# A change to a kernel

A Trainium2 kernel in raw Bass. Each change is traced through the code before it is run; then its result is given, and at the end why.

## The inputs

From the reference program:

~~~python
kernel_name = 'mk_conv_seq_d4_conv_nhwc128_f08b39'
~~~

The reference program's inputs, by name, type and shape:

~~~text
x: float32 [4, 64, 64, 128]
L0_conv_W1: float32 [3, 3, 128, 128]
L0_conv_b1: float32 [128]
L0_conv_W2: float32 [3, 3, 128, 256]
L0_conv_b2: float32 [256]
L0_conv_Wq: float32 [128, 4]
L0_conv_bq: float32 [4]
L0_conv_Wk: float32 [128, 4]
L0_conv_bk: float32 [4]
L0_conv_Wv: float32 [128, 16]
L0_conv_bv: float32 [16]
L0_conv_W3: float32 [128, 128]
L0_conv_b3: float32 [128]
L1_conv_gamma: float32 [1]
L2_conv_W_left: float32 [128, 128]
L2_conv_b_left: float32 [128]
L2_conv_W_right: float32 [128, 128]
L2_conv_b_right: float32 [128]
L2_conv_W_gate: float32 [128, 128]
L2_conv_b_gate: float32 [128]
L2_conv_W_eq: float32 [128, 128]
L2_conv_b_eq: float32 [128]
L2_conv_W_out: float32 [128, 128]
L2_conv_b_out: float32 [128]
L2_conv_ln_scale: float32 [128]
L2_conv_ln_bias: float32 [128]
L3_conv_gamma: float32 [1]
~~~

## The kernel

This version passes the check below. Parts that the changes do not touch are left out, as marked.

~~~python
import numpy as np
import concourse.bass as bass
from concourse import mybir
from contextlib import ExitStack
F32 = mybir.dt.float32
F32R = mybir.dt.float32r
BF16 = mybir.dt.bfloat16
ALU = mybir.AluOpType
ACT = mybir.ActivationFunctionType
AX = mybir.AxisListType
B, H, W, C = 4, 64, 64, 128
N = H * W
P = 128
DQK, DV, HEADS = 4, 16, 8
CHUNK = 512
# ... lines 16 to 18 left out
TILES = CHUNK // P
# ... lines 20 to 25 left out
R = 2
# ... lines 27 to 29 left out
KT = NPOS // P
IHALF = NPOS // 2
G32 = 32
KSLOTS = 10
VSLOTS = 10
# ... lines 35 to 41 left out
def pairs_before(g):
    return sum(pairs(i) for i in range(max(0, g)))
# ... lines 44 to 60 left out
RD_AT = {6: 0, 20: 1}
OUT_AT = 14
def needs_below(g):
    return g + 1 if lc(g) < CHUNKS - 1 else g
LAYERS = [(1, 0), (1, 1), (3, 0), (3, 1), (1, 2), (1, 3), (3, 2), (3, 3)]
NL = len(LAYERS)
PER = 2 * KT
# ... lines 68 to 78 stand in the diff
    return LAYERS[y][1]
def hosted(y):
    return batch(y - 1) if 1 <= y < NL and LAYERS[y - 1][0] == 1 else None
def tile_of(n):
    ih, k = n // KT % 2, n % KT
    return n // PER, ih, SECOND[k] if ih else BLOCKS[0][k // TILES] * TILES + k % TILES
def behind(y, js):
    return PER * y + KT + max(SECOND.index(j) for j in js) + 1
def first_layer(b):
    return LAYERS.index((1, b))
def block_of(n, q):
    y, ih, j = tile_of(n)
    return j // TILES, 2 * ih + q
def turned(n, q):
    a, b = block_of(n, q)
    return TURNED.index((b, a)) if (a, b) in MIRRORED and (b, a) in TURNED else None
def on_tensor(n):
    return None in (turned(n, 0), turned(n, 1))
def energies_upto(n):
# ... lines 98 to 117 stand in the diff
        items += [("ra", hosted(y), 0)] if t == 5 else [("rb", hosted(y), 0)] if t == 6 else []
        if t in OUT_STEP:
            items.append(("oo", hosted(y), OUT_STEP.index(t)))
        if t - 1 in L2_START:
            items.append(("lg", hosted(y), L2_START.index(t - 1)))
    return items
def turns_last(n):
    y, t = divmod(n, PER)
    items = []
    if y >= 1 and t == 2:
# ... lines 128 to 135 stand in the diff
    for n in range(NT + 3):
        order += ([("e", 0, n)] if n < NT and on_tensor(n) else []) + turns_first(n) + turns_last(n)
    return order
ORDER = pair_slots()
PAIR = {item: 2 * (n % 2) for n, item in enumerate(ORDER)}
BEFORE = {item: ORDER[n - 2] if n >= 2 else None for n, item in enumerate(ORDER)}
def build_program(nc, x, W1, b1, W2, b2, Wq, bq, Wk, bk, Wv, bv, W3, b3, gamma1,
# ... lines 143 to 145 left out
    with ctx:
# ... lines 147 to 153 left out
        ident = keep("ident", [P, P])
        half = keep("half", [P, KT])
# ... lines 156 to 160 left out
        zsum = keep("zsum", [P, 3, KT])
        with ExitStack() as one:
# ... lines 163 to 168 left out
            xin = sa("xin", [P, 4, TILES, C])
# ... lines 170 to 186 left out
            vaug = sa("vaug", [P, VSLOTS * TILES, G32])
            prob = sa("prob", [P, 4, 2, CHUNK])
            obuf = sa("obuf", [P, 4, TILES, C])
            atth, attl = sa("atth", [P, CHUNK], F32R), sa("attl", [P, CHUNK], F32R)
            mxh, mxl = sa("mxh", [P, MC], F32R), sa("mxl", [P, MC], F32R)
            mstat = sa("mstat", [P, TILES, P])
            mpart = sa("mpart", [P, TILES, CHUNKS])
            mneg = sa("mneg", [P, 2, TILES])
            mnegh = sa("mnegh", [P, TILES], F32R)
            rden = sa("rden_a", [P, TILES])
        with ExitStack() as two:
# ... lines 198 to 202 left out
            xn = sb("xn", [P, 4, CHUNK])
            square = sb("square", [P, 2, 2 * P])
            d2, rd, gz = sb("d2", [P, KT]), sb("rd", [P, KT]), sb("gz", [P, KT])
# ... lines 206 to 210 left out
            pexp = sb("pexp", [P, 2, IHALF])
            stash = sb("stash", [P, 4, CHUNK])
# ... lines 213 to 216 left out
        psum = ctx.enter_context(nc.psum_tensor("psum", [P, 8, CHUNK], F32))
        XNH, XNL = [xn_planes[:, i * N:(i + 1) * N].rearrange("p (r n) -> p r n", r=R) for i in range(2)]
        QTh, QTl = [t_planes[:, i * N:(i + 1) * N].rearrange("p (k i) -> p k i", i=2 * P) for i in range(2)]
        Ph = pg[:, 0:2 * IHALF].rearrange("p (a n) -> p a n", a=2)
# ... lines 221 to 227 stand in the diff
        c1_bank = {0: bT, 1: bT + 1, 2: bP}
        xt_bank = {0: bA, 1: bB, 2: bC, 3: bS, 4: bS + 1}
        w_loaded = sem("w_loaded")
        w1_loaded, w2_loaded = sem("w1_loaded"), sem("w2_loaded")
        pool_set, dve_set, act_set = sem("pool_set"), sem("dve_set"), sem("act_set")
        out_sent = sem("out_sent")
        mirror_sent = [sem(f"mirror_sent{i}") for i in range(len(TURNED))]
        xt_loaded = [sem(f"xt_loaded{i}") for i in range(2)]
        names_a = """pads x_transposed elu_min elu_exp elu_read xeh_ready xe_ready c1_mm c1h_ready c1_ready
            gate_mm value_mm th_ready ah_ready c3_ready c3h_ready c3l_ready qk_mm tq_ready tk_ready q_ready k_ready
# ... lines 238 to 244 stand in the diff
        x_loaded = [sem(f"x_loaded{i}") for i in range(4)]
        xres_loaded = [sem(f"xres_loaded{i}") for i in range(4)]
        y0_stored = [sem(f"y0_stored{i}") for i in range(4)]
        stage2 = prob[:, :, :, :].rearrange("p a b n -> p (a b n)")[:, 0:TAPS * 2 * C].rearrange("p (t o) -> p t o", o=2 * C)
# ... lines 249 to 257 left out
        def pixels(t, g):
            b, c = divmod(g, CHUNKS)
            return t[b].rearrange("r w c -> (r w) c").rearrange("(k t p) c -> k p t c", t=TILES, p=P)[c]
# ... lines 261 to 264 left out
        def _(sp):
            n = 0
            def load(dst, src):
                nonlocal n
                sp.dma_start(dst, src).then_inc(w_loaded, 16)
                n += 16
            def load_x(g):
                if g >= 4:
                    sp.wait_ge(S["x_transposed"], g - 3)
                sp.dma_start(xin[:, g % 4], pixels(x, g)).then_inc(x_loaded[g % 4], 16)
            def load_residual(g):
                if g >= 4:
                    sp.wait_ge(y0_stored[g % 4], 16 * (g // 4))
                else:
                    sp.wait_ge(dve_set, DVE_SET)
                sp.dma_start(obuf[:, g % 4], pixels(x, g)).then_inc(xres_loaded[g % 4], 16)
            def store_chunk(g):
                sp.wait_ge(S["o_ready"], g + 1)
                sp.dma_start(pixels(y0, g), obuf[:, g % 4]).then_inc(y0_stored[g % 4], 16)
            load_x(0)
            load_x(1)
            sp.dma_start(stage1, W1.rearrange("a b i o -> i (a b) o")).then_inc(w1_loaded, 16)
            for g in range(2, 5):
                load_x(g)
            sp.dma_start(stage2, W2.rearrange("a b i o -> i (a b) o")).then_inc(w2_loaded, 16)
            sp.wait_ge(pool_set, POOL_CLEARED)
# ... lines 291 to 308 left out
            load(bv_rep[:], bass.AP(tensor=bv.tensor, offset=bv.offset, ap=[[0, P], [0, TILES], [1, DV]]))
# ... lines 310 to 315 left out
            def load_batch(b):
                src = y0[b].rearrange("c (h r) k -> r c h k", r=R)
                for r1 in range(R):
                    sp.dma_start(XTb[b % 2][r1:P:R, :].rearrange("p (h k) -> p h k", k=C), src[r1]).then_inc(xt_loaded[b % 2], 16)
            for s in range(NG + 3):
                if s == NG - 2:
                    sp.wait_ge(S["c1_mm"], NG)
# ... lines 323 to 327 left out
                    load_residual(s)
                if chunk_ok(s - 3):
                    store_chunk(s - 3)
            for i in range(4):
# ... lines 332 to 342 stand in the diff
                    sp.wait_ge(mirror_sent[1], TURNED_STEP * (y + 1))
                for u in range(4):
                    for a in range(4):
                        src = staged(y, k)[a * SQ:(a + 1) * SQ].rearrange("p t (k n) -> p (t k) n", n=P)[:, :, u * SQ:(u + 1) * SQ]
                        dst = to[u * SQ:(u + 1) * SQ].rearrange("p t (k n) -> p (t k) n", n=P)[:, :, a * SQ:(a + 1) * SQ]
                        sp.dma_start(dst, src).then_inc(mirror_sent[k], 16)
            def send(y, groups):
                b = batch(y)
                ob = out[b].rearrange("c (g h r) k -> g r c h k", r=R, h=8)
                for g in groups:
                    sp.wait_ge(S["x_pool"], 4 * y + g + 1)
                    sp.wait_ge(S["x_dve"], 4 * y + g + 1)
                    for r1 in range(R):
                        src = XTb[b % 2][r1:P:R, g * 8 * C:(g + 1) * 8 * C].rearrange("p (h k) -> p h k", k=C)
                        sp.dma_start(ob[g, r1], src).then_inc(out_sent, 16)
            sent = 0
            for y in range(NL + 1):
                if y >= 1 and LAYERS[y - 1][0] == 3:
                    send(y - 1, range(2, 4))
                    sent += 1
                    if batch(y - 1) + 2 < B:
                        sp.wait_ge(out_sent, OUT_SENT * sent)
                        load_batch(batch(y - 1) + 2)
                if y < NL:
                    for k in range(len(TURNED)):
# ... lines 368 to 370 left out
            sp.wait_ge(out_sent, OUT_SENT * B)
        @block.tensor
        def _(pe):
            mm, tr = nc.tensor.matmul, nc.tensor.transpose
# ... lines 375 to 378 left out
            def spread(o, v):
                for k in range(TILES):
                    last = tr(o[:, k * P:(k + 1) * P], v[:, k:k + 1].to_broadcast([P, P]), ident[:])
                return last
            def transpose_x(g):
# ... lines 384 to 386 left out
                bank = xt_bank.get(g, bA)
                for t in range(TILES):
                    last = tr(psum[:, bank, t * P:(t + 1) * P], xin[:, g % 4, t, :], ident[:])
                last.then_inc(S["x_transposed"], 1)
            def conv1_tap(g, tap):
                bank = c1_bank.get(g, bA)
# ... lines 393 to 400 left out
                last = three(psum[:, bank, :], w1h[:, tap, :], w1l[:, tap, :],
# ... lines 402 to 404 left out
            def conv2_tap(g, tap, gate):
                bank = bB if gate else bC
# ... lines 407 to 417 left out
                last = three(psum[:, bank, :], w2h[:, tap, o:o + C], w2l[:, tap, o:o + C],
# ... lines 419 to 427 left out
            def project_values(g):
# ... lines 429 to 431 left out
                for t in range(TILES):
                    last = mm(psum[:, bB, t * G32:(t + 1) * G32], c3[:, t * P:(t + 1) * P], wv32[:], start=True, stop=True)
                last.then_inc(S["v_mm"], 1)
            def transpose_c3(g):
                pe.wait_ge(S["k_ready"], g + 1)
                for t in range(TILES):
                    last = tr(psum[:, bC, t * P:(t + 1) * P], c3[:, t * P:(t + 1) * P], ident[:])
                last.then_inc(S["ct_mm"], 1)
            def max_rows(g):
                pe.wait_ge(S["m_ready"], g + 1)
                pe.wait_ge(S["s_drained"], pairs_before(g + 1))
                for t in range(TILES):
                    last = tr(psum[:, bS, t * P:(t + 1) * P], mstat[:, t, :], ident[:])
# ... lines 445 to 458 left out
            def score_pair(g, i):
                tp, kc = divmod(i, lc(g) + 1)
                key = g - lc(g) + kc
                bank = max_bank(g, i)
                diag = kc == lc(g)
                width = 2 * (tp + 1) * P if diag else CHUNK
                for a in range(2):
                    t = 2 * tp + a
                    rows_ = slice(a * G32, (a + 1) * G32)
                    last = mm(psum[:, bank + a, 0:width], qop[rows_, g % 3, t * P:(t + 1) * P], kop[rows_, kslot(key), 0:width],
# ... lines 469 to 471 left out
            def score_mask(g, i):
                tp, kc = divmod(i, lc(g) + 1)
                if kc == lc(g):
                    for a in range(2):
                        t = 2 * tp + a
                        width = 2 * (tp + 1) * P
                        last = mm(psum[:, max_bank(g, i) + a, t * P:width], identb[:], mask_q[:, 0:width - t * P], start=False, stop=True, skip_group_check=True)
# ... lines 479 to 487 left out
            def exp_pair(g, i):
# ... lines 489 to 492 left out
                for a in range(2):
                    rows_ = slice((2 + a) * G32, (3 + a) * G32)
                    last = mm(psum[:, exp_bank(g, i) + a, w0:], kop[rows_, kslot(key), (t0 + a) * P:(t0 + a + 1) * P], qop[rows_, g % 3, w0:],
                              start=True, stop=True)
                if not diag:
                    last.then_inc(S["t_filled"], 1)
            def exp_mask(g, i):
                if i // 2 == lc(g):
                    t0 = 2 * (i % 2)
                    w0 = first_query(g, i)
                    for a in range(2):
                        end = (t0 + a + 1) * P
                        last = mm(psum[:, exp_bank(g, i) + a, w0:end], identb[:], mask_k[:, 4 * P - (end - w0):4 * P], start=False, stop=True, skip_group_check=True)
                    last.then_inc(S["t_filled"], 1)
            def attend(g, n):
# ... lines 508 to 514 left out
                for q in range(4):
                    w0 = first_query(g, 2 * n + q // 2)
                    last = mm(psum[q * G32:(q + 1) * G32, bP, w0:], vaug[:, (key % VSLOTS) * TILES + q, :], prob[:, (e + q // 2) % 4, q % 2, w0:],
                              start=n == 0, stop=n >= lc(g) - q // 2, tile_position=(0, q * G32), skip_group_check=w0 > 0)
                last.then_inc(S["pv_done"], 1)
            def attention_out(g):
# ... lines 521 to 528 left out
                for t in range(TILES):
                    o = psum[:, out_bank(g) + t // 2, (t % 2) * MC:(t % 2 + 1) * MC]
                    ts_ = slice(t * P, (t + 1) * P)
                    mm(o, atth[:, ts_], mxh[:], start=True, stop=False)
                    mm(o, attl[:, ts_], mxh[:], start=False, stop=False)
                    last = mm(o, atth[:, ts_], mxl[:], start=False, stop=True)
                last.then_inc(S["mh_mm"], 1)
            def pair_free(item):
                kind, y, i = BEFORE[item] or (None, 0, 0)
                if kind == "e":
                    pe.wait_ge(S["p_ready"], i + 1)
# ... lines 540 to 546 stand in the diff
                    pe.wait_ge(S["rs_ready"], 3 * y + 1)
                elif kind == "rb":
                    pe.wait_ge(S["rs_ready"], 3 * y + 3)
                elif kind == "pt":
                    pe.wait_ge(S["tl2_ready"], GROUPS * y + i + 1)
                elif kind == "lg":
                    pe.wait_ge(S["u_ready"], GROUPS * y + i + 1)
                    pe.wait_ge(S["sg_ready"], GROUPS * y + i + 1)
                elif kind == "oo":
# ... lines 556 to 560 left out
            def positions(y, kk, bank):
                b = batch(y)
                if LAYERS[y][0] == 1:
                    pe.wait_ge(xt_loaded[b % 2], 32 * (b // 2 + 1))
                else:
                    pe.wait_ge(S["ln_ready"], GROUPS * b + kk + 1)
                for k in range(2):
                    for r2 in range(R):
# ... lines 569 to 577 stand in the diff
                    spread(psum[:, pair + q, :], gz[:, 8 * i + 4 * q:8 * i + 4 * q + 4]).then_inc(S["zrow_mm"], 1)
            def row_sums(b, pair):
                pe.wait_ge(S["xs_ready"], 4 * (b + 1))
                for q in range(4):
                    last = mm(psum[:, pair, 0:H], xpart[:, q, :], rowpair[:], start=q == 0, stop=q == 3)
                last.then_inc(S["ra_mm"], 1)
# ... lines 584 to 586 left out
            def pair_transposed(b, g, pair):
                q = g // 2
                pe.wait_ge(S["x_pool"], 4 * first_layer(b) + q + 1)
                pe.wait_ge(S["x_dve"], 4 * first_layer(b) + q + 1)
                for h in range(H2G):
                    last = tr(psum[:, pair, h * P:(h + 1) * P], XTb[b % 2][:, (H2G * g + h) * C:(H2G * g + h + 1) * C], ident[:])
                last.then_inc(S["p_mm"], 1)
# ... lines 594 to 598 left out
            def outputs(b, k, pair):
                if k >= 1:
                    pe.wait_ge(S["ot_ready"], GROUPS * b + k)
                    for h in range(H2G):
                        last = tr(psum[:, pair + 1, h * P:(h + 1) * P], oT[:, h * P:(h + 1) * P], ident[:])
                    last.then_inc(S["ot_mm"], 1)
# ... lines 605 to 608 left out
            def turn(item):
                kind, y, i = item
                pair = pair_free(item)
                if kind == "qt":
                    positions(y, 2 * i, pair)
                    positions(y, 2 * i + 1, pair + 1)
                elif kind == "rd":
                    inverse_norms(y, i, pair)
                elif kind == "z":
                    scales(y, i, pair)
                elif kind == "ra":
                    row_sums(y, pair)
                elif kind == "rb":
                    right_sums(y, pair)
                elif kind == "pt":
                    pair_transposed(y, i, pair)
                elif kind == "lg":
                    left_and_gate(y, i, pair)
                elif kind == "oo":
                    outputs(y, i, pair)
            def energy(n):
                y, ih, j = tile_of(n)
                if not on_tensor(n):
                    return
# ... lines 633 to 648 stand in the diff
                                     XNH[:, r, i0:i0 + CHUNK], XNL[:, r, i0:i0 + CHUNK], r == 0, r == 1)
                last.then_inc(S["e_mm"], 1)
            def apply(n):
                y, ih, j = tile_of(n)
                if ih == 0 and j % 2 == 0:
                    pe.wait_ge(S["qtl_ready"], 8 * y + j // 2 + 1)
                pe.wait_ge(S["ph_ready"], n + 1)
                pe.wait_ge(S["pl_ready"], n + 1)
                k = n % KT
                if k == 0 and n > 0:
                    pe.wait_ge(S["stash_act"], 2 * (2 * y + ih))
                    pe.wait_ge(S["stash_dve"], 2 * (2 * y + ih))
                for r2 in range(R):
                    for q in range(2):
                        i0 = q * CHUNK
                        last = three(psum[:, 4 + 2 * r2 + q, :], QTh[:, j, r2 * P:(r2 + 1) * P], QTl[:, j, r2 * P:(r2 + 1) * P],
                                     Ph[:, n % 2, i0:i0 + CHUNK], Pl[:, n % 2, i0:i0 + CHUNK], k == 0, k == KT - 1)
                last.then_inc(S["ap_mm"], 1)
# ... lines 667 to 678 left out
            for s in range(NG + 2):
                cm, ce, cy = s - 1, s - 2, s - 3
                for u in range(STEPS):
# ... lines 682 to 691 left out
                    if s < NG:
                        if u < 2 * TAPS:
                            conv2_tap(s, u % TAPS, u < TAPS)
                        elif s + 3 < NG:
                            conv1_tap(s + 3, u - 2 * TAPS)
                    if s == NG and u in QT_AT:
                        if QT_AT[u] == 0:
                            pe.wait_ge(S["ct_done"], NG)
                        else:
                            pe.wait_ge(S["qtl_ready"], QT_AT[u])
                        positions(0, QT_AT[u], bC)
# ... lines 703 to 711 stand in the diff
                    for i in share(s, u):
                        score, exps = chunk_ok(cm) and i < pairs(cm), chunk_ok(ce) and i < pairs(ce)
                        if score:
                            score_free(cm, i)
                        if exps:
# ... lines 717 to 737 left out
            pe.wait_ge(S["xn_ready"], 8)
            for n in range(NT + 3):
                if n < NT:
# ... lines 741 to 745 left out
                for item in turns_first(n):
# ... lines 747 to 754 left out
        def _(act):
            a = nc.scalar.activation
            def elu_exp(g):
                act.wait_ge(S["elu_min"], g + 1)
                e = elu_at(g)
                a(e, e, ACT.Exp).then_inc(S["elu_exp"], 1)
            def elu_at(g):
                return {2: th[:, :], 3: ah[:, :], 4: c3[:, :]}.get(g, ebuf[:, g % 2, :]) if g < 5 else ebuf[:, g % 2, :]
            def elu_high(g):
                act.wait_ge(S["elu_read"], g + 1)
                a(image(xeh, g), rows(elu_at(g)), ACT.Copy).then_inc(S["xeh_ready"], 1)
# ... lines 766 to 768 left out
            def attention_high(g):
# ... lines 770 to 772 left out
                a(atth[:], psum[:, bP, :], ACT.Copy).then_inc(S["att_h"], 1)
            def exp_pair(g, i):
# ... lines 775 to 779 left out
                a(prob[:, e % 4, :, w0:], psum[:, exp_bank(g, i):exp_bank(g, i) + 2, w0:], ACT.Exp).then_inc(S["exp_done"], 1)
            def positions_high(y, kk, bank):
                act.wait_ge(S["qt_mm"], 8 * y + kk + 1)
                if y >= 1:
                    act.wait_ge(S["ap_mm"], behind(y - 1, (2 * kk, 2 * kk + 1)))
                src = psum[:, bank, :].rearrange("p (k i) -> p k i", k=2)
                a(QTh[:, 2 * kk:2 * kk + 2, :], src, ACT.Copy).then_inc(S["qth_ready"], 1)
                for k in range(2):
                    n = 16 * y + 2 * kk + k
                    if n >= 2:
                        act.wait_ge(S["sq_ready"], n - 1)
                    a(square[:, n % 2], src[:, k], ACT.Square, accum_out=d2[:, 2 * kk + k:2 * kk + k + 1]).then_inc(S["sq_ready"], 1)
            def normalised_high(y, i):
                for n in halves_of(i):
                    act.wait_ge(S["xn_ready"], 8 * y + n + 1)
                    a(XNH[:, n % 2, (n // 2) * CHUNK:(n // 2 + 1) * CHUNK], xn[:, n % 4], ACT.Copy).then_inc(S["xnh_ready"], 1)
            def exponential(n):
# ... lines 797 to 804 stand in the diff
                        act.wait_ge(mirror_sent[turned(n, q)], TURNED_STEP * (y + 1))
                cols = slice(j % TILES * P, (j % TILES + 1) * P)
                if not on_tensor(n):
                    first = TURNED_TO[turned(n, 0)]
                    a(pexp[:, n % 2].rearrange("p (q t i) -> p q t i", q=2, t=TILES), slots[:, first:first + 2, :, cols], ACT.Copy,
                      accum_out=zsum[:, ih, j:j + 1]).then_inc(S["p_ready"], 1)
                    return
                pair = PAIR["e", 0, n]
                act.wait_ge(S["e_mm"], energies_upto(n))
                if turned(n, 0) is not None:
                    a(pexp[:, n % 2, 0:CHUNK].rearrange("p (t i) -> p t i", t=TILES), slots[:, TURNED_TO[turned(n, 0)], :, cols], ACT.Copy,
# ... lines 816 to 828 stand in the diff
                    act.wait_ge(S["ap_mm"], n - 1)
                a(Ph[:, n % 2], pexp[:, n % 2], ACT.Copy).then_inc(S["ph_ready"], 1)
            def evacuate(h):
                act.wait_ge(S["ap_mm"], KT * (h + 1))
                if h % 2 == 0:
                    act.wait_ge(mirror_sent[4], TURNED_STEP * (h // 2 + 1))
                if h >= 1:
                    act.wait_ge(S["x_pool"], 2 * h)
                for q in range(2):
                    a(stash[:, q], psum[:, 4 + q, :], ACT.Copy).then_inc(S["stash_act"], 1)
            def turn(item):
# ... lines 840 to 842 left out
                if kind == "qt":
                    positions_high(y, 2 * i, pair)
                    positions_high(y, 2 * i + 1, pair + 1)
                elif kind == "rd":
                    normalised_high(y, i)
                elif kind == "rb":
# ... lines 849 to 851 left out
                    for r in range(R):
                        a(rs2[:, :, r], psum[:, pair, 0:H], ACT.Identity, scale=0.5, bias=bias[:, BR:BR + 1]).then_inc(S["rs_ready"], 1)
                elif kind == "pt":
                    act.wait_ge(S["p_mm"], g + 1)
                    act.wait_ge(S["gt_mm"], g)
                    a(TH[:], psum[:, pair, :], ACT.Copy).then_inc(S["th2_ready"], 1)
                elif kind == "lg":
# ... lines 859 to 861 left out
                elif kind == "oo" and i < GROUPS:
# ... lines 863 to 865 left out
            def gated_high(b, f):
# ... lines 867 to 869 left out
                a(Gh[:], ug[:], ACT.Copy).then_inc(S["gh_ready"], 1)
# ... lines 871 to 941 left out
        def _(dve):
            tt, ts, stt = nc.vector.tensor_tensor, nc.vector.tensor_scalar, nc.vector.scalar_tensor_tensor
# ... lines 944 to 955 left out
            def c1_low(g):
                dve.wait_ge(S["c1h_ready"], g + 1)
                stt(image(c1l, g), rows(psum[:, c1_bank.get(g, bA), :]), bias[:, B1:B1 + 1], image(c1h, g).bitcast(F32),
                    ALU.add, ALU.subtract).then_inc(S["c1_ready"], 1)
            def attention_low(g):
                dve.wait_ge(S["att_h"], g + 1)
                tt(attl[:], psum[:, bP, :], atth[:].bitcast(F32), ALU.subtract).then_inc(S["att_l"], 1)
            def pixels_out(g):
# ... lines 964 to 971 left out
                for t in range(TILES):
                    ins = stt(obuf[:, g % 4, t, :], mh[:, t // 2, t % 2, 0:C], rden[:, t:t + 1], obuf[:, g % 4, t, :], ALU.mult, ALU.add)
                ins.then_inc(S["o_ready"], 1)
            def max_pair(g, i):
# ... lines 976 to 980 left out
                bank = max_bank(g, i)
                red(mpart[:, 2 * tp:2 * tp + 2, kc], psum[:, bank:bank + 2, 0:width], AX.X, ALU.max).then_inc(S["s_drained"], 1)
            def positions_low(y, kk, bank):
                dve.wait_ge(S["qth_ready"], 8 * y + kk + 1)
                dve.wait_ge(S["sq_ready"], 16 * y + 2 * kk + 2)
# ... lines 986 to 997 stand in the diff
                        nc.vector.tensor_copy(XNH[:, n % 2, (n // 2) * CHUNK:(n // 2 + 1) * CHUNK], xn[:, n % 4]).then_inc(S["xnh_ready"], 1)
                for n in halves_of(i)[1::2]:
                    dve.wait_ge(S["xnh_ready"], 8 * y + n + 1)
                    xs = slice((n // 2) * CHUNK, (n // 2 + 1) * CHUNK)
                    tt(XNL[:, 1, xs], xn[:, n % 4], XNH[:, 1, xs].bitcast(F32), ALU.subtract).then_inc(S["xnl_dve"], 1)
            def scale_factors(y, i):
# ... lines 1004 to 1006 left out
                dve.wait_ge(S["p_ready"], behind(y, range(8 * i, 8 * i + 8)))
                tt(gz_, zsum[:, 0, 8 * i:8 * i + 8], zsum[:, 1, 8 * i:8 * i + 8], ALU.add).then_inc(S["gz_step"], 1)
                dve.wait_ge(S["gz_step"], n + 1)
                tt(gz_, gz_, zsum[:, 2, 8 * i:8 * i + 8], ALU.add).then_inc(S["gz_step"], 1)
                dve.wait_ge(S["gz_step"], n + 2)
                nc.vector.reciprocal(gz_, gz_).then_inc(S["gz_step"], 1)
                dve.wait_ge(S["gz_step"], n + 3)
                ts(gz_, gz_, bias[:, gcol:gcol + 1], None, ALU.mult).then_inc(S["gz_step"], 1)
            def scale_half(y, i, pair):
                h = 2 * y + i
                dve.wait_ge(S["stash_act"], 2 * h + 2)
                dve.wait_ge(S["stash_dve"], 2 * h + 2)
                for q in range(2):
                    dve.wait_ge(S["zrow_mm"], 2 * h + q + 1)
                    for r2 in range(R):
                        t = stash[:, 2 * r2 + q]
                        tt(t, t, psum[:, pair + q, :], ALU.mult).then_inc(S["scaled_ready"], 1)
                for q in range(2):
                    dve.wait_ge(S["scaled_ready"], 4 * h + 2 * q + 2)
                    xv = xtv(batch(y))[:, 1, (2 * i + q) * CHUNK:(2 * i + q + 1) * CHUNK]
                    tt(xv, stash[:, 2 + q], xv, ALU.add).then_inc(S["x_dve"], 1)
            def sum_rows(y, i):
                for q in (2 * i, 2 * i + 1):
                    dve.wait_ge(S["x_pool"], 4 * y + q + 1)
                    dve.wait_ge(S["x_dve"], 4 * y + q + 1)
                    red(xpart[:, q, :], XTb[batch(y) % 2][:, q * 8 * C:(q + 1) * 8 * C].rearrange("p (w k) -> p k w", k=C), AX.X, ALU.add).then_inc(S["xs_ready"], 1)
            def turn_squares(n):
                y, ih, j = tile_of(n)
                for q in range(2):
                    if block_of(n, q) not in TURNED:
                        continue
                    k = TURNED.index(block_of(n, q))
                    dve.wait_ge(S["p_ready"], n + 1)
                    if y == 0 and k == 0:
                        dve.wait_ge(S["t_filled"], pairs_before(NG))
                    elif y == 0 and k == 4:
                        dve.wait_ge(mirror_sent[0], TURNED_STEP)
                    elif y == 0:
                        for i in range(4):
                            dve.wait_ge(y0_stored[i], 16 * (NG // 4))
                    elif k in (0, 1):
                        dve.wait_ge(S["p_ready"], behind(y - 1, range(4, 8)))
                    elif k == 2:
# ... lines 1050 to 1056 stand in the diff
            def evacuate(h):
                dve.wait_ge(S["ap_mm"], KT * (h + 1))
                if h % 2 == 0:
                    dve.wait_ge(mirror_sent[4], TURNED_STEP * (h // 2 + 1))
                if h >= 1:
                    dve.wait_ge(S["x_dve"], 2 * h)
                for q in range(2, 4):
                    nc.vector.tensor_copy(stash[:, q], psum[:, 4 + q, :]).then_inc(S["stash_dve"], 1)
            def left_scaled(b, f, pair):
# ... lines 1066 to 1069 left out
                stt(ug[:].rearrange("p (h i) -> p h i", h=H2G), psum[:, pair, :].rearrange("p (h i) -> p h i", h=H2G),
                    bias[:, BL:BL + 1], bcast_mid(rs2, H2G), ALU.add, ALU.mult).then_inc(S["u_ready"], 1)
                dve.wait_ge(S["u_ready"], n + 1)
                dve.wait_ge(S["sg_ready"], n + 1)
                stt(ug[:], sg[:], 1.0, ug[:], ALU.add, ALU.mult).then_inc(S["g_ready"], 1)
            def layer_norm(b, f, pair):
# ... lines 1076 to 1078 left out
                tt(z, psum[:, pair + 1, :], z, ALU.add).then_inc(S["z2_ready"], 1)
# ... lines 1080 to 1090 left out
                for h in range(H2G):
                    zh = z[:, h * C:(h + 1) * C]
                    ins = stt(zh, zh, mv[:, f % 2, h, 0:1], ln_s[:], ALU.subtract, ALU.mult)
# ... lines 1094 to 1149 left out
            tt(bias[:, MKB:MKB + 1], bias[:, MK:MK + 1], bias[:, KB:KB + 1], ALU.mult).then_inc(dve_set, 1)
            nc.vector.memset(densel[:, 1:2], 0.0).then_inc(dve_set, 1)
            red(sq[:, 5, :], W3S.rearrange("p h o -> p o h"), AX.X, ALU.add).then_inc(dve_set, 1)
            tt(sq[:, L_, :], sq[:, L_, :], weq, ALU.add).then_inc(dve_set, 1)
            tt(bias[:, BL:BL + 1], bias[:, BL:BL + 1], bias[:, BE:BE + 1], ALU.add).then_inc(dve_set, 1)
            for col, k in ((B2A, 0.5), (B2B, 0.5), (BG, 0.5), (BR, 32.0)):
                ts(bias[:, col:col + 1], bias[:, col:col + 1], k, None, ALU.mult).then_inc(dve_set, 1)
            dve.wait_ge(act_set, 4)
            tt(sql[:], sq[:, 0:5, :], sqh[:].bitcast(F32), ALU.subtract).then_inc(dve_set, 1)
            tt(mxl[:, 0:C], sq[:, 5, :], mxh[:, 0:C].bitcast(F32), ALU.subtract).then_inc(dve_set, 1)
            dve.wait_ge(dve_set, DVE_SET)
            for s in range(NG + 2):
                cm, ce, cy = s - 1, s - 2, s - 3
                for u in range(STEPS):
                    if u == 0 and s + 2 < NG:
                        c1_low(s + 2)
                    if u == 2 and chunk_ok(ce):
                        dve.wait_ge(S["m_mm"], ce + 1)
                        tt(qop[:, ce % 3, :], psum[:, bS, :], qop[:, ce % 3, :].bitcast(F32), ALU.add).then_inc(S["mq_ready"], 1)
# ... lines 1169 to 1174 left out
                    if u == 5 and chunk_ok(cm):
# ... lines 1176 to 1178 left out
                        tt(o_, psum[:, bC, :], o_, ALU.add).then_inc(S["ct_done"], 1)
# ... lines 1180 to 1183 left out
                    if u == 25 and s < NG:
# ... lines 1185 to 1187 left out
                        stt(qop[:, s % 3, :], psum[:, bB, :], bias[:, QB:QB + 1], tq[:].bitcast(F32), ALU.add, ALU.subtract).then_inc(S["q_ready"], 1)
                        dve.wait_ge(S["tk_ready"], s + 1)
                        stt(kop[:, kslot(s), :], psum[:, bC, :], bias[:, KB:KB + 1], tk[:].bitcast(F32), ALU.add, ALU.subtract).then_inc(S["k_ready"], 1)
                    for i in share(s, u):
                        if chunk_ok(cm) and i < pairs(cm):
                            max_pair(cm, i)
# ... lines 1194 to 1202 stand in the diff
                        dve.wait_ge(S["v_mm"], s + 1)
                        if s >= 3:
                            dve.wait_ge(S["pv_done"], pairs_before(s - 2) // 2)
                        src = psum[:, bB, 0:TILES * G32].rearrange("p (t d) -> p t d", d=G32)[:, :, 0:DV]
                        v0 = (s % VSLOTS) * TILES
                        tt(vaug[:, v0:v0 + TILES, 0:DV], src, bv_rep[:], ALU.add).then_inc(S["v_ready"], 1)
                    if s < NG:
                        if u == 19:
# ... lines 1211 to 1217 left out
                            stt(c3[:], th[:], 1.0, ah[:], ALU.add, ALU.mult).then_inc(S["c3_ready"], 1)
                if chunk_ok(cm):
# ... lines 1220 to 1222 left out
                    ts(mneg[:, 1, :], mneg[:, 0, :], -1.0, 1e9, ALU.mult, ALU.min).then_inc(S["max_step"], 1)
# ... lines 1224 to 1228 left out
                    nc.vector.tensor_copy(ms_[:, :, :, 0], mh_.unsqueeze(2).to_broadcast([P, TILES, 4]))
                    tt(ms_[:, :, :, 1], mneg[:, 1, :].unsqueeze(2).to_broadcast([P, TILES, 4]), mh_.unsqueeze(2).to_broadcast([P, TILES, 4]),
                       ALU.subtract).then_inc(S["m_ready"], 1)
            attention_low(NG - 1)
            for n in range(NT + 3):
                y, t = divmod(n, PER)
                if t == 0 and y >= 1:
                    scale_factors(y - 1, 1)
                for item in turns_first(n):
# ... lines 1238 to 1240 left out
                if n < NT:
                    dve.wait_ge(S["ph_ready"], n + 1)
                    tt(Pl[:, n % 2], pexp[:, n % 2], Ph[:, n % 2].bitcast(F32), ALU.subtract).then_inc(S["pl_ready"], 1)
# ... lines 1244 to 1255 left out
        def _(gp):
            tt, ts, ms, sel = nc.gpsimd.tensor_tensor, nc.gpsimd.tensor_scalar, nc.gpsimd.memset, nc.gpsimd.affine_select
# ... lines 1258 to 1284 left out
            link(ms(half[:], -0.5))
            link(ms(rowpair[:], 1.0))
            link(ms(zsum[:, 2, :], 0.0))
# ... lines 1288 to 1290 left out
            def elu_low(g):
                gp.wait_ge(S["xeh_ready"], g + 1)
                tt(image(xel, g), rows(elu_at(g)), image(xeh, g).bitcast(F32), ALU.subtract).then_inc(S["xe_ready"], 1)
            gp.wait_ge(S["pads"], PADS)
# ... lines 1295 to 1309 left out
            gp.wait_ge(w_loaded, W_LOADS)
            for s in range(NG + 3):
                if s + 5 < NG:
                    elu_low(s + 5)
                if s < NG:
                    gp.wait_ge(xres_loaded[s % 4], 16 * (s // 4 + 1))
                    o_ = obuf[:, s % 4]
                    tt(o_, o_, bcast_mid(b3_rep, TILES), ALU.add).then_inc(S["xb_ready"], 1)
                    gp.wait_ge(S["c3h_ready"], s + 1)
                    if s >= 1:
# ... lines 1320 to 1339 stand in the diff
                    xv = xtv(batch(y))[:, 0, (2 * i + q) * CHUNK:(2 * i + q + 1) * CHUNK]
                    tt(xv, stash[:, q], xv, ALU.add).then_inc(S["x_pool"], 1)
            def gated_low(b, f):
                n = GROUPS * b + f
                gp.wait_ge(S["gh_ready"], n + 1)
                gp.wait_ge(S["o_mm"], n)
                tt(Gl[:], ug[:], Gh[:].bitcast(F32), ALU.subtract).then_inc(S["gl_ready"], 1)
            def scale_norm(b, f):
                n = GROUPS * b + f
                gp.wait_ge(S["st_ready"], 2 * n + 2)
                ts(rstd[:, f % 2], mv[:, f % 2, :, 1], EPS_L, None, ALU.add).then_inc(S["eps_ready"], 1)
                gp.wait_ge(S["eps_ready"], n + 1)
                tt(rstd[:, f % 2], rstd[:, f % 2], half[:, 0:1].to_broadcast([P, H2G]), ALU.pow).then_inc(S["rstd_ready"], 1)
                gp.wait_ge(S["rstd_ready"], n + 1)
                gp.wait_ge(S["centred_ready"], n + 1)
                z = XTb[b % 2][:, f * CHUNK:(f + 1) * CHUNK].rearrange("p (h k) -> p h k", k=C)
# ... lines 1356 to 1376 stand in the diff
                        gated_low(k, i)
POOL_IDENT = 2
POOL_CLEARED = POOL_IDENT + 4
POOL_SET = POOL_CLEARED + 3 + 7 + 7
# ... lines 1381 to 1384 left out
OUT_SENT = 4 * R * 16
# ... lines 1386 to 1395 left out
def kernel(**inputs):
# ... lines 1397 to 1400 left out
    for name in _INS:
        a = np.ascontiguousarray(inputs[name])
        arrays["in_" + name] = a
        args.append(nc.dram_tensor("in_" + name, a.shape, mybir.dt.from_np(a.dtype), kind="ExternalInput").ap())
    args.append(nc.dram_tensor("out_x", (B, H, W, C), F32, kind="ExternalOutput").ap())
# ... lines 1406 to 1408 left out
~~~

## The check

Each version is built for the chip and then run in the instruction-level simulator with its race detector on. The run must end, and the outputs must be finite and agree with the reference within bounds. A version can fail by a data race, a semaphore race, a deadlock, NaN or inf, wrong values, a read of memory that it has not written, or a refusal by the build. The simulator fills memory that was never written with NaN and refuses most reads of bytes that still belong to an earlier tile. The race detector takes semaphore waits and drains, with what follows from them, as order. Queue order serves between TensorE's matmuls and transposes, except in the row-tile case below; on another engine it does not order a compute instruction's write after an earlier compute instruction's read, whatever the distance. It also counts as data races, when nothing orders them, two engines on one PSUM bank and 32-partition quadrant, reads included; two matmuls from different row tiles of one tiling mode into one bank and quadrant; and two Pool instructions in which different Q7 cores both read or both write the same 16 partitions, the cores being counted from each operand's start partition. A wait on an engine's compute instruction covers its earlier compute instructions. Most reads of SBUF or PSUM bytes last written under another tensor's name are refused, padding included.

## Change 1, to the kernel above

~~~diff
--- before.py
+++ after.py
@@ -68,11 +68,9 @@
 NT = NL * PER
 BLOCKS = [(0, 2, 3, 1)]
 MIRRORED = {(1, 0), (0, 2), (1, 2), (0, 3), (1, 3), (3, 2)}
-KEPT = (2, 3)
-KEPT_SLOT = 4
-SECOND = [0, 1, 8, 2, 3, 9, 4, 5, 10, 6, 7, 11, 12, 13, 14, 15]
-TURNED = [(0, 1), (2, 0), (2, 1), (3, 0), (3, 1)]
-TURNED_TO = [4, 0, 2, 1, 3]
+SECOND = [0, 8, 9, 1, 10, 2, 11, 3, 4, 5, 6, 7, 12, 13, 14, 15]
+TURNED = [(0, 1), (2, 0), (2, 1), (3, 0), (3, 1), (2, 3)]
+TURNED_TO = [4, 0, 2, 1, 3, 0]
 TURNED_STEP = 16 * 16
 SQ = 32
 def batch(y):
@@ -98,20 +96,17 @@
     return sum(on_tensor(m) for m in range(n + 1))
 def turned_upto(n):
     return sum(block_of(m, q) in TURNED for m in range(n + 1) for q in range(2))
-def kept_upto(n):
-    return sum(block_of(m, q) == KEPT for m in range(n + 1) for q in range(2))
-QUARTERS = [(0, 1), (2,), (3,)]
-L2_START = [6, 8, 10, 12, 14, 17, 20, 23]
-OUT_STEP = [8, 10, 12, 14, 16, 19, 22, 25, 27]
-def halves_of(i):
-    return [2 * q + r for q in QUARTERS[i] for r in range(R)]
+L2_START = [6, 8, 10, 12, 14, 17, 19, 21]
+OUT_STEP = [8, 10, 12, 14, 16, 19, 21, 23, 25]
+def halves_of(q):
+    return [2 * q + r for r in range(R)]
 def turns_first(n):
     y, t = divmod(n, PER)
     items = []
     if 1 <= y < NL:
-        items += [("rd", y, 1)] if t == 0 else [("qt", y, 3)] if t == 2 else [("rd", y, 2)] if t == 4 else []
+        items += [("rd", y, 2)] if t == 0 else [("qt", y, 3)] if t == 2 else [("rd", y, 3)] if t == 4 else []
     if y + 1 < NL:
-        items += [("qt", y + 1, 0)] if t == 23 else [("rd", y + 1, 0)] if t == 30 else []
+        items += [("rd", y + 1, 0)] if t == 29 else [("rd", y + 1, 1)] if t == 31 else []
     if y < NL and t == 28:
         items.append(("z", y, 0))
     if y < NL and hosted(y) is not None:
@@ -128,8 +123,8 @@
         items.append(("z", y - 1, 1))
     if y < NL and hosted(y) is not None and t in L2_START:
         items.append(("pt", hosted(y), L2_START.index(t)))
-    if y + 1 < NL and t in (28, 30):
-        items.append(("qt", y + 1, t // 2 - 13))
+    if y + 1 < NL and t in (26, 29, 31):
+        items.append(("qt", y + 1, (26, 29, 31).index(t)))
     return items
 def pair_slots():
     order = []
@@ -221,7 +216,7 @@
         Pl = pg[:, 2 * IHALF:4 * IHALF].rearrange("p (a n) -> p a n", a=2)
         slots = kept[:, :, :].rearrange("p (i t) n -> p i t n", t=TILES)
         def staged(y, k):
-            return stash if k == 4 or (y, k) == (0, 0) else slots[:, (3, 2, 1, 3)[k]]
+            return stash if k == 4 or (y, k) == (0, 0) else slots[:, (3, 2, 1, 3, None, 4)[k]]
         def xtv(b):
             return XTb[b % 2][:, :].rearrange("p (n r) -> p r n", r=R)
         bA, bB, bC, bS, bT, bP = 0, 1, 2, 3, 5, 7
@@ -238,7 +233,7 @@
             v_mm v_ready s_filled s_drained max_step m_ready m_mm mq_ready t_filled exp_done pv_done att_h att_l
             ct_mm ct_done xb_ready mh_mm den_step o_ready""".split()
         names_b = """qt_mm qth_ready sq_ready qtl_ready rd_ready rdrow_mm xn_ready xnh_ready xnl_pool xnl_dve
-            e_mm kept_done turn_done p_ready ph_ready pl_ready ap_mm stash_act stash_dve gz_step zrow_mm scaled_ready x_pool x_dve
+            e_mm turn_done p_ready ph_ready pl_ready ap_mm stash_act stash_dve gz_step zrow_mm scaled_ready x_pool x_dve
             xs_ready ra_mm rs_mm rs_ready p_mm th2_ready tl2_ready lr_mm gt_mm sg_ready u_ready g_ready gh_ready gl_ready
             o_mm ot_ready ot_mm z2_ready st_ready eps_ready rstd_ready centred_ready ln_ready m_step""".split()
         S = {n: sem(n) for n in names_a + names_b}
@@ -332,11 +327,13 @@
                 sp.wait_ge(y0_stored[i], 16 * (NG // 4))
             def mirror(y, k):
                 to = slots[:, TURNED_TO[k]]
-                sp.wait_ge(S["turn_done"], turned_upto(PER * y + (3, 7, 7, 11, 11)[k]))
+                sp.wait_ge(S["turn_done"], turned_upto(behind(y, range(8, 12)) - 1 if k == 5 else PER * y + (3, 7, 7, 11, 11)[k]))
                 if k == 0 and y >= 1:
-                    sp.wait_ge(S["e_mm"], energies_upto(PER * y - 1))
+                    sp.wait_ge(mirror_sent[5], TURNED_STEP * y)
                 elif k == 1 and y >= 1:
-                    sp.wait_ge(S["p_ready"], behind(y - 1, range(4)))
+                    sp.wait_ge(S["p_ready"], PER * y)
+                elif k == 5:
+                    sp.wait_ge(S["p_ready"], behind(y, range(4)))
                 elif k >= 2:
                     sp.wait_ge(mirror_sent[k - 1], TURNED_STEP * (y + 1))
                 if k == 3:
@@ -540,7 +537,7 @@
                 elif kind == "qt":
                     pe.wait_ge(S["qtl_ready"], 8 * y + 2 * i + 2)
                 elif kind == "rd":
-                    pe.wait_ge(S["xn_ready"], 8 * y + (4, 6, 8)[i])
+                    pe.wait_ge(S["xn_ready"], 8 * y + 2 * i + 2)
                 elif kind == "z":
                     pe.wait_ge(S["scaled_ready"], 8 * y + 4 * (i + 1))
                 elif kind == "ra":
@@ -569,9 +566,8 @@
                         last = tr(psum[:, bank, (2 * k + r2) * P:(2 * k + r2 + 1) * P], xtv(b)[:, r2, (2 * kk + k) * P:(2 * kk + k + 1) * P], ident[:])
                 last.then_inc(S["qt_mm"], 1)
             def inverse_norms(y, i, bank):
-                pe.wait_ge(S["rd_ready"], 3 * y + i + 1)
-                for b, q in enumerate(QUARTERS[i]):
-                    spread(psum[:, bank + b, :], rd[:, 4 * q:4 * q + 4]).then_inc(S["rdrow_mm"], 1)
+                pe.wait_ge(S["rd_ready"], 4 * y + i + 1)
+                spread(psum[:, bank, :], rd[:, 4 * i:4 * i + 4]).then_inc(S["rdrow_mm"], 1)
             def scales(y, i, pair):
                 pe.wait_ge(S["gz_step"], 4 * (2 * y + i) + 4)
                 for q in range(2):
@@ -633,16 +629,13 @@
                 pair = pair_free(("e", 0, n))
                 if ih == 0 and j in (0, 8, 12):
                     for part in ("xnl_pool", "xnl_dve"):
-                        pe.wait_ge(S[part], 4 * y + {0: 2, 8: 3, 12: 4}[j])
+                        pe.wait_ge(S[part], 4 * y + {0: 1, 8: 3, 12: 4}[j])
                 for q in range(2):
-                    J, Q = block_of(n, q)
                     if turned(n, q) is not None:
                         continue
-                    if (J, Q) in MIRRORED:
-                        pe.wait_ge(S["kept_done"], kept_upto(behind(y, range(8, 12)) - 1))
-                        for t in range(TILES):
-                            last = tr(psum[:, pair + q, t * P:(t + 1) * P], slots[:, KEPT_SLOT, t, (j % TILES) * P:(j % TILES + 1) * P], ident[:])
-                        continue
+                    if ih == 0 and j == 0 and q == 1:
+                        for part in ("xnl_pool", "xnl_dve"):
+                            pe.wait_ge(S[part], 4 * y + 2)
                     i0 = ih * IHALF + q * CHUNK
                     for r in range(R):
                         last = three(psum[:, pair + q, :], XNH[:, r, j * P:(j + 1) * P], XNL[:, r, j * P:(j + 1) * P],
@@ -703,9 +696,8 @@
                     if s == NG + 1 and u in RD_AT:
                         pe.wait_ge(S["qtl_ready"], 8)
                         pe.wait_ge(S["o_ready"], cy + RD_AT[u])
-                        inverse_norms(0, RD_AT[u], bB)
-                        if RD_AT[u] == 1:
-                            inverse_norms(0, 2, bC)
+                        inverse_norms(0, 2 * RD_AT[u], bB)
+                        inverse_norms(0, 2 * RD_AT[u] + 1, bC)
                     if s == NG + 1 and u == OUT_AT:
                         pe.wait_ge(S["xn_ready"], 4)
                         attention_out(cy)
@@ -797,8 +789,6 @@
                 y, ih, j = tile_of(n)
                 if n >= 2:
                     act.wait_ge(S["pl_ready"], n - 1)
-                    if kept_upto(n - 2):
-                        act.wait_ge(S["kept_done"], kept_upto(n - 2))
                     act.wait_ge(S["turn_done"], turned_upto(n - 2))
                 for q in range(2):
                     if turned(n, q) is not None:
@@ -816,13 +806,7 @@
                       accum_out=zsum[:, 2, j:j + 1])
                     a(pexp[:, n % 2, CHUNK:2 * CHUNK], psum[:, pair + 1, :], ACT.Exp, accum_out=zsum[:, ih, j:j + 1]).then_inc(S["p_ready"], 1)
                     return
-                mirrored = [block_of(n, q) in MIRRORED for q in range(2)]
-                if mirrored[0] == mirrored[1]:
-                    a(pexp[:, n % 2], psum[:, pair:pair + 2, :], ACT.Copy if mirrored[0] else ACT.Exp,
-                      accum_out=zsum[:, ih, j:j + 1]).then_inc(S["p_ready"], 1)
-                else:
-                    a(pexp[:, n % 2, 0:CHUNK], psum[:, pair, :], ACT.Copy, accum_out=zsum[:, 2, j:j + 1])
-                    a(pexp[:, n % 2, CHUNK:2 * CHUNK], psum[:, pair + 1, :], ACT.Exp, accum_out=zsum[:, ih, j:j + 1]).then_inc(S["p_ready"], 1)
+                a(pexp[:, n % 2], psum[:, pair:pair + 2, :], ACT.Exp, accum_out=zsum[:, ih, j:j + 1]).then_inc(S["p_ready"], 1)
             def exponential_high(n):
                 act.wait_ge(S["p_ready"], n + 1)
                 if n >= 2:
@@ -986,12 +970,12 @@
                 tt(QTl[:, 2 * kk:2 * kk + 2, :], psum[:, bank, :].rearrange("p (k i) -> p k i", k=2),
                    QTh[:, 2 * kk:2 * kk + 2, :].bitcast(F32), ALU.subtract).then_inc(S["qtl_ready"], 1)
             def normalise(y, i, bank):
-                if y == 0 and i == 1:
-                    dve.wait_ge(S["xnl_pool"], 2)
+                if y == 0 and i >= 2:
+                    dve.wait_ge(S["xnl_pool"], i)
                 for n in halves_of(i):
                     q = n // 2
                     dve.wait_ge(S["rdrow_mm"], 4 * y + q + 1)
-                    tt(xn[:, n % 4], xtv(batch(y))[:, n % 2, q * CHUNK:(q + 1) * CHUNK], psum[:, bank + q - QUARTERS[i][0], :], ALU.mult).then_inc(S["xn_ready"], 1)
+                    tt(xn[:, n % 4], xtv(batch(y))[:, n % 2, q * CHUNK:(q + 1) * CHUNK], psum[:, bank, :], ALU.mult).then_inc(S["xn_ready"], 1)
                 if y == 0:
                     for n in halves_of(i):
                         dve.wait_ge(S["xn_ready"], n + 1)
@@ -1050,7 +1034,7 @@
                         dve.wait_ge(S["p_ready"], behind(y - 1, range(4)))
                     elif k == 3:
                         dve.wait_ge(mirror_sent[0], TURNED_STEP * (y + 1))
-                    else:
+                    elif k == 4:
                         dve.wait_ge(S["x_pool"], 4 * y)
                         dve.wait_ge(S["x_dve"], 4 * y)
                     nc.vector.transpose(staged(y, k)[:, j % TILES], pexp[:, n % 2, q * CHUNK:(q + 1) * CHUNK]).then_inc(S["turn_done"], 1)
@@ -1194,9 +1178,8 @@
                     if s == NG and u in QT_AT:
                         positions_low(0, QT_AT[u], bC)
                     if s == NG + 1 and u in RD_AT:
-                        normalise(0, RD_AT[u], bB)
-                        if RD_AT[u] == 1:
-                            normalise(0, 2, bC)
+                        normalise(0, 2 * RD_AT[u], bB)
+                        normalise(0, 2 * RD_AT[u] + 1, bC)
                     if s == NG + 1 and u == OUT_AT:
                         pixels_out(cy)
                     if u == 21 and s < NG:
@@ -1320,20 +1303,12 @@
                         gp.wait_ge(S["qk_mm"], s)
                     tt(c3l[:], c3[:], c3h[:].bitcast(F32), ALU.subtract).then_inc(S["c3l_ready"], 1)
             def inverse_norm(y, i):
-                lo, hi = 4 * QUARTERS[i][0], 4 * QUARTERS[i][-1] + 4
-                gp.wait_ge(S["sq_ready"], 16 * y + hi)
-                tt(rd[:, lo:hi], d2[:, lo:hi], half[:, 0:hi - lo], ALU.pow).then_inc(S["rd_ready"], 1)
+                gp.wait_ge(S["sq_ready"], 16 * y + 4 * i + 4)
+                tt(rd[:, 4 * i:4 * i + 4], d2[:, 4 * i:4 * i + 4], half[:, 0:4], ALU.pow).then_inc(S["rd_ready"], 1)
             def normalised_low(y, i):
-                for q in QUARTERS[i]:
-                    gp.wait_ge(S["xnh_ready"], 8 * y + 2 * q + 1)
-                    xs = slice(q * CHUNK, (q + 1) * CHUNK)
-                    tt(XNL[:, 0, xs], xn[:, 2 * q % 4], XNH[:, 0, xs].bitcast(F32), ALU.subtract).then_inc(S["xnl_pool"], 1)
-            def keep_tiles(n):
-                y, ih, j = tile_of(n)
-                for q in range(2):
-                    if block_of(n, q) == KEPT:
-                        gp.wait_ge(S["p_ready"], n + 1)
-                        nc.gpsimd.tensor_copy(slots[:, KEPT_SLOT, j % TILES], pexp[:, n % 2, q * CHUNK:(q + 1) * CHUNK]).then_inc(S["kept_done"], 1)
+                gp.wait_ge(S["xnh_ready"], 8 * y + 2 * i + 1)
+                xs = slice(i * CHUNK, (i + 1) * CHUNK)
+                tt(XNL[:, 0, xs], xn[:, 2 * i % 4], XNH[:, 0, xs].bitcast(F32), ALU.subtract).then_inc(S["xnl_pool"], 1)
             def add_rows(y, i):
                 for q in range(2):
                     gp.wait_ge(S["scaled_ready"], 8 * y + 4 * i + 2 * q + 1)
@@ -1356,21 +1331,19 @@
                 tt(z, z, rstd[:, f % 2].unsqueeze(2).to_broadcast([P, H2G, C]), ALU.mult).then_inc(S["m_step"], 1)
                 gp.wait_ge(S["m_step"], n + 1)
                 tt(z, z, bcast_mid(ln_b, H2G), ALU.add).then_inc(S["ln_ready"], 1)
-            for i in range(3):
+            for i in range(4):
                 inverse_norm(0, i)
-            for i in range(3):
+            for i in range(4):
                 normalised_low(0, i)
             for n in range(NT + 3):
-                if n < NT:
-                    keep_tiles(n)
                 for kind, k, i in turns_first(n) + turns_last(n):
                     if kind == "rd":
                         normalised_low(k, i)
                     elif kind == "z":
                         add_rows(k, i)
                 for kind, k, i in turns_first(n - 1) + turns_last(n - 1):
-                    if kind == "qt" and i >= 1:
-                        inverse_norm(k, i - 1)
+                    if kind == "qt":
+                        inverse_norm(k, i)
                     elif kind == "oo" and i >= 1:
                         scale_norm(k, i - 1)
                     elif kind == "lg":
~~~

### Trace

1. The diff, hunk by hunk.
 - Constants: KEPT and KEPT_SLOT go, SECOND is reordered, TURNED gains (2,3) with target slot 0.
 - `kept_upto` and QUARTERS go; L2_START and OUT_STEP get earlier late steps; `halves_of(q)` covers one quarter.
 - `turns_first` and `turns_last`: rd becomes four items (t = 29, 31, 0, 4), qt moves to t = 26, 29, 31, 2.
 - `staged` gains slot 4 for k = 5; semaphore kept_done goes.
 - SP `mirror`: new waits for k = 0, 1 and 5.
 - PE: `pair_free` for rd, `inverse_norms` with one bank per quarter, xnl waits in `energy` split, transposes from the kept slot removed, phase-one calls doubled into bB and bC.
 - ACT: kept_done wait and Copy branch removed.
 - DVE: `normalise` uses one bank, waits xnl_pool for y == 0; `turn_squares` last branch is k == 4 only.
 - Pool: `inverse_norm` and `normalised_low` per quarter, `keep_tiles` removed, item loop now runs `inverse_norm(k, i)` for every qt.

2. Sizes: N = 4096 and R = 2 give 2048 positions, so KT = 16 and PER = 32, in agreement with `16 * y` in the square counts. Second-half steps are n = 32y + 16 + index in SECOND. Tiles 0..3 are at t = 16, 19, 21, 23; tiles 8..11 at 17, 18, 20, 22; tiles 4..7 at 24..27; tiles 12..15 at 28..31.

3. Does slot 4 hold the (1,0) image when DVE stages (2,3) there? ACT reads slot 4 at t = 12..15. DVE stages k = 5 from t = 17 after `dve.wait_ge(S["p_ready"], n + 1)`, which covers those reads. The next writer, mirror(y+1, 0), waits `mirror_sent[5]` ≥ 256·(y+1), so the staged data has been read. Closed.

4. Does the mirror into slot 0 overwrite (0,2) too soon? `behind(y, range(4))` = 32y + 16 + 7 + 1 = 32y + 24, so p_ready covers t = 23, the last reader. Its source wait is `turned_upto(behind(y, range(8, 12)) - 1)`, through t = 22, where tile 11 is turned. Readers at t = 28..31 wait mirror_sent[5]. The next use, mirror(y+1, 1), waits p_ready 32(y+1). Closed.

5. Can ACT still treat block 3? For t = 28, turned(n,0) = 5 and turned(n,1) is None. The two-part branch copies slot 0 with zsum[:, 2, j], then takes Exp of bank pair + 1. Energy skips q = 0 and fills q = 1. No mirrored pair is left for the removed Copy branch. Values agree.

6. Is xn overwritten early? Quarter 2 reuses xn slots 0 and 1. At y = 0 DVE waits xnl_pool ≥ 2, and ≥ 3 for quarter 3, more than the needed reads. At y ≥ 1, PE energy(32y) waits both xnl counts at 4y + 2 before inverse_norms(y, 2), and DVE waits rdrow_mm after it. Ordered.

7. Energy at j = 0: q = 0 needs quarter 0 only, wait 4y + 1; q = 1 adds the wait 4y + 2. j = 8 needs 3 and j = 12 needs 4. Each quarter adds one to each part, so the counts match.

8. Now the Pool item loop, by hand. At iteration n it runs first `turns_first(n) + turns_last(n)`, calling `normalised_low` for rd. Only afterwards does it run `turns_first(n - 1) + turns_last(n - 1)`, calling `inverse_norm` for qt.
 - qt(1,0) is at n = 26, so inverse_norm(1,0) is at iteration 27; rd(1,0) is at 29. In order.
 - qt(1,1) is at n = 29, so inverse_norm(1,1) is at iteration 30; rd(1,1) is at 31. In order.
 - qt(1,2) is at n = 31, so inverse_norm(1,2) is in the second loop of iteration 32. rd(1,2) is in turns_first(32), since divmod gives y = 1, t = 0, so normalised_low(1,2) is in the first loop of iteration 32.
 - qt(1,3) is at n = 34, inverse_norm at 35, rd(1,3) at 36. In order.

9. Does normalised_low(1,2) really need inverse_norm(1,2)? Pool waits `xnh_ready` ≥ 8 + 4 + 1 = 13. Layer 0 gives 8, rd(1,0) and rd(1,1) give 4, so the count stands at 12. The 13th comes from ACT normalised_high(1,2), after `xn_ready` ≥ 13. DVE makes that in normalise(1,2), halves [4, 5], after `rdrow_mm` ≥ 4 + 2 + 1 = 7. PE posts the seventh in inverse_norms(1,2), after `pe.wait_ge(S["rd_ready"], 4 * y + i + 1)` = 7. rd_ready has four from layer 0 plus inverse_norm(1,0) and (1,1), that is 6. The seventh is the Pool instruction queued behind the blocked wait.

10. Is another incrementer of rd_ready or xnh_ready able to break this? rd_ready is incremented only in `inverse_norm`. xnh_ready is raised by normalised_high for y ≥ 1 in item order, and its DVE copy is limited to y == 0. The GPSIMD page of the Trainium skill describes one broadcast queue popped by all cores; a wait on that stream is not passed by later code of the same stream. Before the change, rd(y,1) at t = 0 needed the inverse norm driven by qt at t = 30, issued at iteration 31, so the order held.

11. Remaining places: qt1 at t = 29 waits for ap_mm at 28, a distance of two steps, as the former qt at t = 28 waited for 27; the hidden apply placement decides neither the cycle above nor its certainty. Late steps of L2 keep lg before oo: 18/19, 20/21, 22/23. Nothing fails earlier there.

12. Forecast: the uses of slots 0 and 4 are ordered, and the values agree. The Pool stream stops at iteration 32 on xnh_ready 13 while PE waits rd_ready 7, on every schedule. With DVE, ACT and PE waiting round the same ring, the run should not end.

Verdict before the run: it deadlocks (chance of passing: 3 in 100).

### Result

The version failed with a data race.

~~~text
RaceCondition: Single-core race (core 0)
READ(rd) without proper synchronization with prior op WRITE(rd) which is Pool instruction #146, but this READ is only synchronized with Pool instructions through #145.
Prior Instruction I-25622 :  PL TensorTensor wait:S[sq_ready]>=20 out=[dt.float32@rd_set:[[16, 128], [1, 4]]] in=[dt.float32@d2_set:[[16, 128], [1, 4]], dt.float32@half_set:[[16, 128], [1, 4]]] op=AluOpType.pow  update:S[rd_ready]++1
Current Instruction I-9103 :  PE Matmult wait:S[rd_ready]>=5 out=[dt.float32@psum_set:[[4096, 128], [1, 128]]] in=[dt.float32@ident_set:[[128, 128], [1, 128]], dt.float32@rd_set:[[16, 128], [0, 128]]] start_tensor_calc=True stop_tensor_calc=True is_transpose=True tile_size=(128, 128) tile_position=(0, 0) 
~~~

## Trying a fix

PE's read is `inverse_norms(1,0)`, waiting rd_ready>=5. Pool #146, waiting sq_ready>=20, is `inverse_norm(1,0)`, but it posts the sixth increment. At n = 0 Pool scans `turns_last(n - 1)`. `divmod(-1, 32)` gives y = -1, t = 31, and the changed tuple `(26, 29, 31)` admits it, so ("qt", 0, 2) repeats `inverse_norm(0,2)` as a fifth increment. Step 10 missed it. Both helpers must refuse negative y; `turns_first` carries the same slip at 31. That makes steps 8 and 9 bite: `normalised_low(1,2)` precedes `inverse_norm(1,2)` in iteration 32. The repair must put that inverse norm first. Moving rd(y,2) to t = 1 does so before energy t = 4; moving qt2 to t = 30 would instead make its bank wait on qt1 earlier.

~~~diff
--- before.py
+++ after.py
@@ -105,6 +105,6 @@
     items = []
     if 1 <= y < NL:
-        items += [("rd", y, 2)] if t == 0 else [("qt", y, 3)] if t == 2 else [("rd", y, 3)] if t == 4 else []
-    if y + 1 < NL:
+        items += [("rd", y, 2)] if t == 1 else [("qt", y, 3)] if t == 2 else [("rd", y, 3)] if t == 4 else []
+    if 0 <= y < NL - 1:
         items += [("rd", y + 1, 0)] if t == 29 else [("rd", y + 1, 1)] if t == 31 else []
     if y < NL and t == 28:
@@ -124,5 +124,5 @@
     if y < NL and hosted(y) is not None and t in L2_START:
         items.append(("pt", hosted(y), L2_START.index(t)))
-    if y + 1 < NL and t in (26, 29, 31):
+    if 0 <= y < NL - 1 and t in (26, 29, 31):
         items.append(("qt", y + 1, (26, 29, 31).index(t)))
     return items
~~~

With the phantom item gone, rd_ready counts exactly four per layer, so 5 means `inverse_norm(1,0)`. `inverse_norm(y,2)` then runs one Pool iteration before `normalised_low(y,2)`, and energy at t = 4 still waits for quarter 2. The bank rotation follows `ORDER` and changes around t = 1; the left-out loop bodies, with the placement of apply and evacuate, could still close a ring there. That is the main risk, and it looks moderate. Chance of passing: 77 in 100.

The patched version passed the check.

The run confirms the two guards and the move to t = 1 together; no hunk ran alone, and the patched version was not run on a chip. The patch cures the miscount and the queue order, and gives up one step of lead for rd(y, 2). "Both helpers must refuse negative y" is false: the second Pool loop has no "rd" branch, so the `turns_first` guard changes nothing there. An empty list at n = 0 in that loop would serve in place of the `turns_last` guard; the order of the second fault would still have to be mended.

## Why change 1 failed

A count orders a read after a write only if no surplus increment can stand in for that write's own. The `turns_last` tuple sets this, through the Pool loop that starts at n - 1 = -1. Before the change `t in (28, 30)` and t == 23 gave no qt at t = 31.

The second fault's rule: an engine must not wait on a result that needs its own later instruction. Before the change, rd(y, 1) at t = 0 needed only the inverse norm issued at iteration 31.

A chip would be harmed, by the code (not run). For quarter 2 of layer 1, Pool reaches the pow only after `normalised_low(1, 2)`, which depends on PE's read. PE must therefore take layer 0's norms. Engines synchronise only through semaphores, as the Trainium skill's overview page states.

The trace in hindsight. Step 8 claimed the Pool item loop "by hand" but began at n = 26 and left out n = 0.

Step 9 then assumed "rd_ready has four from layer 0". The code gives five, so after `inverse_norm(1, 0)` and `(1, 1)` the count is 7, not 6. PE's wait for 7 can pass, xnh_ready can reach 13, and Pool can go on. The ring of steps 9, 11 and 12 does not close in the failing version, because the surplus increment opens it, at the price of a stale read.

Step 10 asked the right question, found rd_ready incremented only in `inverse_norm`, and stopped without listing every call. Evaluating `turns_last(-1)` from the printed lines would have shown the extra one.

The order problem that step 9 described is real once the count is correct. The patched version does not have it: rd(y, 2) at t == 1 comes an iteration after `inverse_norm(y, 2)`.

To carry over. When a change edits a step table that a loop also reads at n - 1, evaluate the table at n = -1, where `divmod` wraps to the last step. Count every call that raises a semaphore before declaring a wait on it unreachable.
